# A change to a kernel

A Trainium2 kernel in raw Bass. Each change is traced through the code before it is run; then its result is given, and at the end why.

## The inputs

From the reference program:

~~~python
kernel_name = 'mk_seq_preln_d1_jaxref_r8_60cff7'
_drawn_inputs = setup_inputs
def setup_inputs(seed: int=0):
    np.random.seed(seed)
    _w = jnp.asarray
    def _L0_attn_setup():
        import jax, jax.numpy as jnp
        import numpy as np
        D_MODEL, D_STATE, BATCH, SEQ_LEN = (128, 64, 4, 512)
        key = jax.random.key(seed)
        k1, k2, k3, k4 = jax.random.split(key, 4)
        x = jax.random.normal(k1, (BATCH, SEQ_LEN, D_MODEL), dtype=jnp.float32)
        A = jax.random.normal(k2, (D_STATE, D_STATE), dtype=jnp.float32) * 0.01
        B = jax.random.normal(k3, (D_STATE, D_MODEL), dtype=jnp.float32) * 0.01
        C = jax.random.normal(k4, (D_MODEL, D_STATE), dtype=jnp.float32) * 0.01
        D = jnp.ones((D_MODEL,), dtype=jnp.float32)
        return {'x': x, 'A': A, 'B': B, 'C': C, 'D': D}
    _L0_attn_in = _L0_attn_setup()
    def _L0_ffn_setup():
        import jax, jax.numpy as jnp
        import numpy as np
        B, S, H, F, E = (1, 256, 128, 256, 8)
        def _swiglu(x, wg, wu, wd):
            return jax.nn.silu(x @ wg.T) * (x @ wu.T) @ wd.T
        key = jax.random.key(seed)
        ks = jax.random.split(key, 8)
        sc = 1.0 / np.sqrt(H)
        scf = 1.0 / np.sqrt(F)
        return {'hidden_states': jax.random.normal(ks[0], (B, S, H), jnp.float32), 'gate_w': jax.random.normal(ks[1], (E, H), jnp.float32) * sc, 'shared_gate': jax.random.normal(ks[2], (F, H), jnp.float32) * sc, 'shared_up': jax.random.normal(ks[3], (F, H), jnp.float32) * sc, 'shared_down': jax.random.normal(ks[4], (H, F), jnp.float32) * scf, 'r_gate': jax.random.normal(ks[5], (E, F, H), jnp.float32) * sc, 'r_up': jax.random.normal(ks[6], (E, F, H), jnp.float32) * sc, 'r_down': jax.random.normal(ks[7], (E, H, F), jnp.float32) * scf}
    _L0_ffn_in = _L0_ffn_setup()
    _d = {'L0_attn_x': _L0_attn_in['x'], 'L0_attn_A': _L0_attn_in['A'], 'L0_attn_B': _L0_attn_in['B'], 'L0_attn_C': _L0_attn_in['C'], 'L0_attn_D': _L0_attn_in['D'], 'L0_ffn_gate_w': _L0_ffn_in['gate_w'], 'L0_ffn_shared_gate': _L0_ffn_in['shared_gate'], 'L0_ffn_shared_up': _L0_ffn_in['shared_up'], 'L0_ffn_shared_down': _L0_ffn_in['shared_down'], 'L0_ffn_r_gate': _L0_ffn_in['r_gate'], 'L0_ffn_r_up': _L0_ffn_in['r_up'], 'L0_ffn_r_down': _L0_ffn_in['r_down']}
    _x0 = _d['L0_attn_x']
    _d['L0_attn_x'] = jax.random.normal(jax.random.fold_in(jax.random.key(seed), 1), (16, 512, 128), dtype=_x0.dtype)
    del _x0
    return _d
def setup_inputs(seed=0):
    import zlib
    import numpy as np
    out = dict(_drawn_inputs(seed))
    spreads = {'L0_attn_D': (1.0, 0.2)}
    factors = {'L0_attn_A': 35.827, 'L0_attn_B': 4.788, 'L0_attn_C': 4.686}
    for name, (base, spread) in spreads.items():
        noise = np.random.default_rng([zlib.crc32(name.encode()), seed]).standard_normal(out[name].shape)
        drawn = base * np.exp(spread * noise) if base else spread * noise
        out[name] = jnp.asarray(drawn.astype(out[name].dtype))
    for name, factor in factors.items():
        out[name] = (out[name] * factor).astype(out[name].dtype)
    return out
~~~

## The kernel

This version passes the check below. Parts that the changes do not touch are left out, as marked.

~~~python
from contextlib import ExitStack
import numpy as np
import concourse.bass as bass
from concourse import mybir
P = 128
F32 = mybir.dt.float32
F16 = mybir.dt.float16
I32 = mybir.dt.int32
ALU = mybir.AluOpType
ACT = mybir.ActivationFunctionType
AX = mybir.AxisListType.X
MAX_OF_PARTITIONS = bass.bass_isa.ReduceOp.max
SUB = 128
SH = 2
SLOTS = SUB * SH
ROW = 136
PITCH = 65
REGION = PITCH * P
BIG_EXPONENT = 0x7F800000
LN_EPS = 1e-5
X_SCALE = 256.0
W_SCALE = 1024.0
H_SCALE = 0.25
XRING = 8
XTRING = 4
HRING = 4
ROUTE = 5
def columns(widths):
    out, c0 = {}, 0
    for name, width in widths:
        out[name] = slice(c0, c0 + width)
        c0 += width
    return out, c0
def const_layout(E, PT, TILES):
    return columns((("identity", P), ("b_w", P // 2), ("c_w", P), ("a_col", 1), ("d_bc", P), ("router", E),
                    ("numbers", PT * E), ("segment", E * (PT + 1)), ("region", E), ("ones_e", E),
                    ("tile_no", TILES), ("partition", 1)))
def after(engine, semaphore, count):
    if count > 0:
        engine.wait_ge(semaphore, count)
def block_kernel(nc, x, weights, consts, tri_ones, token_ids, out):
    BATCH, SEQ, D = x.shape
    N = D // 2
    F = 2 * D
    EW = weights.shape[2] // F
    E = EW - 1
    FC = F // P
    T = BATCH * SEQ
    NT = T // P
    BT = SEQ // P
    PT = 2 * BT
    PAIRS = BATCH // 2
    BLOCKS = BATCH
    SUBS = NT + E
    TILES = SUBS // SH
    assert D == P and FC == 2 and SUBS % SH == 0 and SEQ == 512
    col, CW = const_layout(E, PT, SUBS)
    table = nc.dram_tensor("table", (E * REGION + E * P, ROW), F32, kind="Internal").ap()
    out_rows = out
    with ExitStack() as ctx:
        def sb(name, shape, dtype=F32):
            return ctx.enter_context(nc.sbuf_tensor(name, shape, dtype))
        def sem(name):
            return ctx.enter_context(nc.semaphore(name))
        x1 = sb("x1", [P, NT, D])
        rows = sb("rows", [P, NT, ROW])
        pads = sb("pads", [P, 2 * E, ROW])
        n2T_hi = sb("n2T_hi", [P, T], F16)
        n2T_lo = sb("n2T_lo", [P, T], F16)
        w_split = sb("w_split", [P, 3, EW, 2, F], F16)
        w_full = sb("w_full", [P, 3, EW * F])
        const = sb("const", [P, CW])
        tri = sb("tri", [P, P], F16)
        ones = sb("ones", [P, P], F16)
        ids = sb("ids", [P, NT + 2 * E], I32)
        router_split = sb("router_split", [P, 2, E], F16)
        eps1 = sb("eps1", [P, 1])
        eps2 = sb("eps2", [P, 1])
        w_max = sb("w_max", [P, 4])
        w_top = sb("w_top", [P, 4])
        w_pow = sb("w_pow", [P, 4])
        w_inv = sb("w_inv", [P, 4])
        w_mul = sb("w_mul", [P, 4])
        g_scale = sb("g_scale", [P, 1])
        l_scale = sb("l_scale", [P, 1])
        h_scale = sb("h_scale", [P, 1])
        o_scale = sb("o_scale", [P, 3])
# ... lines 88 to 90 left out
        r1 = sb("r1", [P, PT])
        n1 = sb("n1", [P, PT, D])
        n1T = [sb(f"n1T{b}", [P, SEQ]) for b in range(2)]
        z = sb("z", [P, PT, D])
# ... lines 95 to 99 left out
        nb2 = sb("nb2", [P, PT])
        top_logit = sb("top_logit", [P, NT])
        score = sb("score", [P, NT])
        is_top = sb("is_top", [P, PT, E])
        first_top = sb("first_top", [P, PT])
        one_hot = [sb(f"one_hot{k}", [P, E, PT + 1], F16) for k in range(2)]
        before = [sb(f"before{k}", [P, E, PT + 1], F16) for k in range(2)]
        picked = sb("picked", [P, PT, E])
        place = sb("place", [P, NT], I32)
        pad_place = sb("pad_place", [P, E], I32)
        tiles_f = sb("tiles_f", [P, E])
        tiles_i = sb("tiles_i", [P, E], I32)
        end_tile = sb("end_tile", [P, E])
        gain = sb("gain", [P, E])
        ended = sb("ended", [P, SUBS, E])
        tile_expert_f = sb("tile_expert_f", [P, SUBS])
        tile_weights = sb("tile_weights", [P, SUBS], I32)
        tile_rows_f = sb("tile_rows_f", [P, SUBS])
        tile_rows = sb("tile_rows", [P, SUBS], I32)
        silu = [n1T[0][:], n1T[1][:]]
        hid = [z[:, BT * c:BT * (c + 1), :].rearrange("p t d -> p (t d)") for c in range(2)]
        hid_hi = [sb(f"hid_hi{k}", [P, SEQ], F16) for k in range(HRING)]
        hid_lo = [sb(f"hid_lo{k}", [P, SEQ], F16) for k in range(HRING)]
        x_in = [w_full[:, 0, SH * ROW * k:SH * ROW * (k + 1)].rearrange("p (s r) -> p s r", s=SH) for k in range(XRING)]
        result = [w_full[:, 1, SLOTS * k:SLOTS * (k + 1)] for k in range(XRING)]
        xT_hi = [sb(f"xT_hi{k}", [P, SLOTS], F16) for k in range(XTRING)]
        xT_lo = [sb(f"xT_lo{k}", [P, SLOTS], F16) for k in range(XTRING)]
        bank = [ctx.enter_context(nc.psum_tensor(f"bank{k}", [P, 512], F32)) for k in range(8)]
        identity = const[:, col["identity"]]
        b_w = const[:, col["b_w"]]
        c_w = const[:, col["c_w"]]
        a_col = const[:, col["a_col"]]
        d_bc = const[:, col["d_bc"]]
        router_f = const[:, col["router"]]
        region_of = const[:, col["region"]]
        ones_e = const[:, col["ones_e"]]
        tile_no = const[:, col["tile_no"]]
        partition_no = const[:, col["partition"]]
        numbers = bank[7][:, 2 * PT * E:3 * PT * E].rearrange("p (t e) -> p t e", t=PT)
        segment = bank[7][:, 4 * PT * E:4 * PT * E + E * (PT + 1)]
        minus_mean = bank[3][:, 0:PT]
        s_const, s_tri, s_ids = sem("consts_loaded"), sem("tri_loaded"), sem("ids_loaded")
        s_x = [sem(f"x_loaded{q}") for q in range(PAIRS)]
        s_w = [sem(f"weights_loaded{k}") for k in range(3)]
        s_eps = sem("eps_set")
        s_rowset, s_padset, s_dummy = sem("row_ids_set"), sem("pads_set"), sem("dummy_rows_stored")
        s_parked = sem("psum_constants_set")
        s_rlo = sem("router_lo_ready")
        s_wmax, s_wtop, s_scale = sem("weight_max_ready"), sem("weight_top_ready"), sem("scale_steps")
        s_whi, s_wlo = sem("weights_hi"), sem("weights_lo")
        s_bn1, s_mv1, s_sd1, s_r1 = sem("stats1_done"), sem("mv1_ready"), sem("sd1_ready"), sem("r1_ready")
        s_n1, s_t1, s_n1T, s_bu = sem("n1_ready"), sem("n1_transposed"), sem("n1T_ready"), sem("bu_ready")
        s_h, s_y, s_zm, s_z, s_x1 = sem("h_ready"), sem("y_ready"), sem("d_n1_ready"), sem("z_ready"), sem("x1_ready")
        s_bn2, s_mv2, s_sd2 = sem("stats2_done"), sem("mv2_ready"), sem("sd2_ready")
        s_r2, s_nb2, s_n2 = sem("r2_steps"), sem("nb2_ready"), sem("n2_ready")
        s_t2, s_hi, s_lo = sem("n2_transposed"), sem("n2T_hi_ready"), sem("n2T_lo_ready")
        s_logit, s_route = sem("logits_ready"), sem("route_steps")
        s_carry, s_before = sem("carry_ready"), sem("before_ready")
        s_rank, s_picked, s_place = sem("ranks_ready"), sem("picked_ready"), sem("place_ready")
        s_score, s_xs = sem("score_ready"), sem("scaled_rows_ready")
        s_scattered = [sem(f"rows_scattered{k}") for k in range(4)]
        s_count, s_map = sem("expert_counts_ready"), sem("tile_map_steps")
        s_g, s_u, s_silu, s_hid = sem("sh_gate"), sem("sh_up"), sem("sh_silu"), sem("sh_hidden")
        s_hh, s_hl, s_o, s_base = sem("sh_hidden_hi"), sem("sh_hidden_lo"), sem("sh_down"), sem("sh_base")
        s_outb = sem("base_stored")
        s_xin = [sem(f"tile_loaded{k}") for k in range(XRING)]
        s_xt, s_xh, s_xl = sem("tile_transposed"), sem("tile_hi"), sem("tile_lo")
        r_g, r_u, r_silu, r_hid = sem("ro_gate"), sem("ro_up"), sem("ro_silu"), sem("ro_hidden")
        r_hh, r_hl, r_o, r_out = sem("ro_hidden_hi"), sem("ro_hidden_lo"), sem("ro_down"), sem("result_ready")
        s_stored = [sem(f"result_stored{k}") for k in range(XRING)]
        MAP = 12
        PADS_AT = 1
        GROUP = 2
        x_tiles = x.rearrange("b (t p) d -> p (b t) d", p=P)
        base_tiles = out_rows[0:T, :].rearrange("(n p) d -> p n d", p=P)
        block = ctx.enter_context(nc.Block())
        @block.sync
        def _(sp):
            def load_x(q):
                sp.dma_start(x1[:, PT * q:PT * (q + 1), :], x_tiles[:, PT * q:PT * (q + 1), :]).then_inc(s_x[q], 16)
            load_x(0)
            sp.dma_start(const[:], consts).then_inc(s_const, 16)
            load_x(1)
            sp.dma_start(tri[:], tri_ones[:, 0:P]).then_inc(s_tri, 16)
            sp.dma_start(ones[:], tri_ones[:, P:2 * P]).then_inc(s_tri, 16)
            sp.dma_start(ids[:], token_ids).then_inc(s_ids, 16)
            for k in range(3):
                sp.dma_start(w_full[:, k, :], weights[k]).then_inc(s_w[k], 16)
            for q in range(2, PAIRS):
                load_x(q)
            sp.wait_ge(s_padset, 2)
            sp.dma_start(table[E * REGION:, :].rearrange("(n p) r -> p n r", p=P), pads[:, E:2 * E, :]).then_inc(s_dummy, 16)
            def store_base(b):
                sp.wait_ge(s_base, b + 1)
                sp.dma_start(base_tiles[:, b * BT:(b + 1) * BT, :], x1[:, b * BT:(b + 1) * BT, :]).then_inc(s_outb, 16)
            row_reg = [nc.sync.alloc_register(f"row{s}") for s in range(SH)]
            def load_tile(j):
                k = j % XRING
                after(sp, s_stored[k], 16 * SH * (j // XRING))
                for s in range(SH):
                    nc.sync.reg_load(row_reg[s], tile_rows[0:1, SH * j + s:SH * j + s + 1])
                    row = nc.sync.snap(row_reg[s], min_val=0, max_val=E * REGION + (E - 1) * P)
                    sp.dma_start(x_in[k][:, s, :], table[bass.ds(row, P), :]).then_inc(s_xin[k], 16)
            for b in range(BLOCKS - 2):
                store_base(b)
            sp.wait_ge(s_wlo, 6)
            sp.wait_ge(s_map, MAP)
            sp.wait_ge(s_dummy, 16)
            for k in range(4):
                sp.wait_ge(s_scattered[k], 16 * (NT + E) // 4)
            for j in range(4):
                load_tile(j)
            for b in range(BLOCKS - 2, BLOCKS):
                store_base(b)
            for j in range(4, TILES):
                load_tile(j)
            sp.wait_ge(s_outb, 16 * BLOCKS)
            for k in range(XRING):
                sp.wait_ge(s_stored[k], 16 * SH * ((TILES - 1 - k) // XRING + 1))
        @block.tensor
        def _(pe):
            mm = nc.tensor.matmul
            def transpose_n1(q):
                for b in range(2):
                    pe.wait_ge(s_n1, q * 2 + b + 1)
                    after(pe, s_n1T, q * 2 + b)
                    for t in range(BT):
                        last = nc.tensor.transpose(bank[0][:, P * t:P * (t + 1)], n1[:, BT * b + t, :], identity)
                    last.then_inc(s_t1, 1)
            def bu(q):
                pe.wait_ge(s_n1T, q * 2 + 2)
                after(pe, s_h, q)
                for b in range(2):
                    last = mm(bank[2][N * b:N * (b + 1), :], b_w, n1T[b][:], start=True, stop=True)
                last.then_inc(s_bu, 1)
            def y(q):
                pe.wait_ge(s_h, q + 1)
                after(pe, s_x1, q * 2)
                after(pe, s_nb2, q)
                for t in range(BT):
                    for b in range(2):
                        last = mm(bank[3 + b][:, P * t:P * (t + 1)], h[N * b:N * (b + 1), P * t:P * (t + 1)],
                                  c_w[N * b:N * (b + 1), :], start=True, stop=True)
                last.then_inc(s_y, 1)
            def transpose_n2(q):
                for b in range(2):
                    pe.wait_ge(s_n2, q * 2 + b + 1)
                    after(pe, s_lo, q * 2 + (b - 1))
                    for t in range(BT):
                        i = q * PT + BT * b + t
                        last = nc.tensor.transpose(bank[5 + b][:, P * t:P * (t + 1)], rows[:, i, 0:D], identity)
                    last.then_inc(s_t2, 1)
# ... lines 252 to 265 left out
            def ranks(q):
                if q == 0:
                    pe.wait_ge(s_tri, 32)
                pe.wait_ge(s_before, q + 1)
                after(pe, s_picked, q)
                o = bank[1][:, 0:PT * E].rearrange("p (t e) -> p t e", t=PT)
                mm(o, tri[:], one_hot[q % 2][:, :, 1:PT + 1].rearrange("p e t -> p t e"), start=True, stop=False)
                mm(o, ones[:], before[q % 2][:, :, 0:PT].rearrange("p e t -> p t e"), start=False, stop=True).then_inc(s_rank, 1)
            def counts():
                pe.wait_ge(s_picked, PAIRS)
                mm(bank[1][:, 0:E], ones[:], before[(PAIRS - 1) % 2][:, :, PT], start=True, stop=True).then_inc(s_count, 1)
            def shared_gate_up(b):
                tok = slice(b * SEQ, (b + 1) * SEQ)
                for c in range(FC):
                    f = slice(P * c, P * (c + 1))
                    for kind, first_bank, used, done in ((0, 2, s_silu, s_g), (1, 4, s_hid, s_u)):
                        after(pe, used, b * FC + (c - FC + 1))
                        o = bank[first_bank + c][:]
                        mm(o, w_split[:, kind, 0, 0, f], n2T_hi[:, tok], start=True, stop=False)
                        mm(o, w_split[:, kind, 0, 0, f], n2T_lo[:, tok], start=False, stop=False)
                        mm(o, w_split[:, kind, 0, 1, f], n2T_hi[:, tok], start=False, stop=True).then_inc(done, 1)
            def shared_down(b):
                par = b % 2
# ... lines 289 to 300 left out
            def transpose_tile(j):
                pe.wait_ge(s_xin[j % XRING], 16 * SH * (j // XRING + 1))
                after(pe, s_xl, j - 1)
                for s in range(SH):
                    last = nc.tensor.transpose(bank[j % 2][:, P * s:P * (s + 1)], x_in[j % XRING][:, s, 0:D], identity)
                last.then_inc(s_xt, 1)
            w_flat = w_split[:].rearrange("p k e h f -> p (k e h f)")
            expert_reg = [[nc.tensor.alloc_register(f"expert{k}_{s}") for s in range(SH)] for k in range(3)]
            def load_expert(j):
                for s in range(SH):
                    nc.tensor.reg_load(expert_reg[j % 3][s], tile_weights[0:1, SH * j + s:SH * j + s + 1])
            def expert(j, s):
                return nc.tensor.snap(expert_reg[j % 3][s], min_val=0, max_val=E * 2 * F)
            def w_of(kind, e, part, c):
                return w_flat[:, bass.ds(e + ((kind * EW) * 2 + part) * F + P * c, P)]
            def routed_gate_up(j):
# ... lines 317 to 319 left out
                for kind, first_bank, used, done in ((0, 2, r_silu, r_g), (1, 4, r_hid, r_u)):
                    after(pe, used, j - 1)
                    for s, e in enumerate(experts):
                        slot = slice(SUB * s, SUB * (s + 1))
                        for c in range(FC):
# ... lines 325 to 327 left out
                            last = mm(o, w_of(kind, e, 1, c), xT_hi[k][:, slot], start=False, stop=True)
                    last.then_inc(done, 1)
            def routed_down(j):
                pe.wait_ge(r_hl, j + 1)
# ... lines 332 to 357 left out
            for b in range(BLOCKS + 1):
# ... lines 359 to 362 left out
                if b >= 1 and b < BLOCKS:
                    shared_down(b - 1)
            pe.wait_ge(s_map, MAP)
            pe.wait_ge(s_wlo, 6)
            load_expert(0)
# ... lines 368 to 370 left out
            pe.wait_ge(s_silu, BLOCKS * FC)
            pe.wait_ge(s_hid, BLOCKS * FC)
            for j in range(TILES + 2):
                if j + 2 < TILES:
# ... lines 375 to 384 left out
        def _(act):
            run = nc.scalar.activation
            def std1(q):
                act.wait_ge(s_mv1, q + 1)
                run(sd1[:], mv1[:, :, 1], ACT.Sqrt, bias=eps1[:, 0:1]).then_inc(s_sd1, 1)
            def std2(q):
                act.wait_ge(s_mv2, q + 1)
                run(sd2[:], mv2[:, :, 1], ACT.Sqrt, bias=eps2[:, 0:1], scale=X_SCALE ** -2).then_inc(s_sd2, 1)
            def copy_n1T(q):
                for b in range(2):
                    act.wait_ge(s_t1, q * 2 + b + 1)
                    after(act, s_bu, q)
                    run(n1T[b][:], bank[0][:], ACT.Copy).then_inc(s_n1T, 1)
            def norm2(q):
                act.wait_ge(s_nb2, q + 1)
                for t in range(PT):
                    i = q * PT + t
                    last = run(rows[:, i, 0:D], x1[:, i, :], ACT.Identity, bias=nb2[:, t:t + 1], scale=r2[:, t:t + 1])
                    if t % BT == BT - 1:
                        last.then_inc(s_n2, 1)
            def split_hi(q):
                for b in range(2):
                    act.wait_ge(s_t2, q * 2 + b + 1)
                    tok = slice((q * 2 + b) * SEQ, (q * 2 + b + 1) * SEQ)
                    run(n2T_hi[:, tok], bank[5 + b][:], ACT.Copy).then_inc(s_hi, 1)
            def scores(g):
                act.wait_ge(s_route, ROUTE * GROUP * (g + 1))
                of = slice(g * GROUP * PT, (g + 1) * GROUP * PT)
                run(score[:, of], top_logit[:, of], ACT.Sigmoid, scale=l_scale[:, 0:1]).then_inc(s_score, 1)
            def scaled_rows(q, tiles=range(PT)):
                act.wait_ge(s_score, q // GROUP + 1)
                act.wait_ge(s_t2, q * 2 + 2)
                for t in tiles:
                    i = q * PT + t
                    run(rows[:, i, 0:D], rows[:, i, 0:D], ACT.Copy, scale=score[:, i:i + 1]).then_inc(s_xs, 1)
            def router_hi():
                act.wait_ge(s_scale, 4)
                run(router_split[:, 0, :], router_f, ACT.Copy, scale=w_mul[:, 0:1]).then_inc(s_whi, 1)
            def weights_hi(k, experts):
                act.wait_ge(s_scale, 10)
                run(w_split[:, k, experts, 0, :], w_full[:, k, :].rearrange("p (e f) -> p e f", e=EW)[:, experts],
                    ACT.Copy, scale=w_mul[:, 1 + k:2 + k]).then_inc(s_whi, 1)
# ... lines 427 to 448 left out
            def shared_silu(s, c):
                act.wait_ge(s_g, s + 1)
                after(act, s_hid, s - 1)
                run(silu[c], bank[2 + c][:], ACT.Silu, scale=g_scale[:, 0:1]).then_inc(s_silu, 1)
            def shared_hi(s, c, b):
                act.wait_ge(s_hid, s + 1)
                after(act, s_o, b - 1)
                run(hid_hi[2 * (b % 2) + c][:], hid[c], ACT.Copy).then_inc(s_hh, 1)
            def tile_hi(j):
                act.wait_ge(s_xt, j + 1)
                after(act, r_u, j - XTRING + 1)
                run(xT_hi[j % XTRING][:], bank[j % 2][:, 0:SLOTS], ACT.Copy).then_inc(s_xh, 1)
            def routed_silu(j):
                act.wait_ge(r_g, j + 1)
                after(act, r_hid, j - 1)
                run(silu[j % 2], bank[2 + j % 2][:], ACT.Silu, scale=g_scale[:, 0:1]).then_inc(r_silu, 1)
            def routed_hi(j):
                act.wait_ge(r_hid, j + 1)
                after(act, r_o, j - HRING + 1)
                run(hid_hi[j % HRING][:], hid[j % 2], ACT.Copy).then_inc(r_hh, 1)
            def routed_result(j):
                k = j % XRING
                act.wait_ge(r_o, j + 1)
                after(act, s_stored[k], 16 * SH * (j // XRING))
                run(result[k], bank[6 + j % 2][:, 0:SLOTS], ACT.Copy, scale=o_scale[:, 0:1]).then_inc(r_out, 1)
            scores(PAIRS // GROUP - 1)
            for b in range(BLOCKS + 1):
# ... lines 476 to 481 left out
                if b < 4:
                    scaled_rows(PAIRS - 2 + b // 2, range(b % 2 * BT, b % 2 * BT + BT))
            act.wait_ge(s_hid, BLOCKS * FC)
            act.wait_ge(s_o, BLOCKS)
            act.wait_ge(s_wlo, 6)
            for j in range(-2, TILES + 2):
                if 0 <= j - 1 < TILES:
                    routed_hi(j - 1)
                if j + 2 < TILES:
                    tile_hi(j + 2)
                if 0 <= j < TILES:
                    routed_silu(j)
                if j >= 2:
                    routed_result(j - 2)
        @block.vector
        def _(dve):
            v = nc.vector
            def power_of_two(of, steps_before):
                v.tensor_scalar(w_top[:, of], w_top[:, of], 2.0 ** -60, None, ALU.max).then_inc(s_scale, 1)
                dve.wait_ge(s_scale, steps_before + 1)
                v.tensor_scalar(w_pow[:, of].bitcast(I32), w_top[:, of].bitcast(I32), BIG_EXPONENT, None,
                                ALU.bitwise_and).then_inc(s_scale, 1)
                dve.wait_ge(s_scale, steps_before + 2)
                v.reciprocal(w_inv[:, of], w_pow[:, of]).then_inc(s_scale, 1)
                dve.wait_ge(s_scale, steps_before + 3)
                v.tensor_scalar(w_mul[:, of], w_inv[:, of], W_SCALE, None, ALU.mult).then_inc(s_scale, 1)
            def norm1_stats(q):
                dve.wait_ge(s_x[q], 16)
                for t in range(PT):
                    last = v.bn_stats(stats1[:, t, :], x1[:, q * PT + t, :])
                last.then_inc(s_bn1, 1)
                dve.wait_ge(s_bn1, q + 1)
                after(dve, s_sd1, q)
                for t in range(PT):
                    last = v.bn_aggr(mv1[:, t, :], stats1[:, t, :])
                last.then_inc(s_mv1, 1)
            def norm1(q):
                dve.wait_ge(s_sd1, q + 1)
                v.reciprocal(r1[:], sd1[:]).then_inc(s_r1, 1)
                dve.wait_ge(s_r1, q + 1)
                after(dve, s_t1, q * 2)
                after(dve, s_z, q)
                for t in range(PT):
                    last = v.tensor_scalar(n1[:, t, :], x1[:, q * PT + t, :], mv1[:, t, 0:1], r1[:, t:t + 1],
                                           ALU.subtract, ALU.mult)
                    if t % BT == BT - 1:
                        last.then_inc(s_n1, 1)
            def scan(q):
                dve.wait_ge(s_bu, q + 1)
                after(dve, s_y, q)
                v.tensor_tensor_scan(h[:], a_col.to_broadcast([P, SEQ]), bank[2][:], 0.0,
                                     ALU.mult, ALU.add).then_inc(s_h, 1)
            def residual(q):
                dve.wait_ge(s_z, q + 1)
                dve.wait_ge(s_y, q + 1)
                for b in range(2):
                    own = x1[:, q * PT + b * BT:q * PT + (b + 1) * BT, :]
                    v.tensor_tensor(out=own, in0=bank[3 + b][:].rearrange("p (t d) -> p t d", t=BT),
                                    in1=z[:, BT * b:BT * (b + 1), :], op=ALU.add).then_inc(s_x1, 1)
                dve.wait_ge(s_x1, q * 2 + 2)
                for t in range(PT):
                    last = v.bn_stats(stats2[:, t, :], x1[:, q * PT + t, :])
                last.then_inc(s_bn2, 1)
                dve.wait_ge(s_bn2, q + 1)
                after(dve, s_sd2, q)
                for t in range(PT):
                    last = v.bn_aggr(mv2[:, t, :], stats2[:, t, :])
                last.then_inc(s_mv2, 1)
            def norm2_scales(q):
                dve.wait_ge(s_mv2, q + 1)
                v.tensor_scalar(minus_mean, mv2[:, :, 0], -1.0, None, ALU.mult).then_inc(s_r2, 1)
                dve.wait_ge(s_sd2, q + 1)
                after(dve, s_n2, q * 2)
                v.reciprocal(r2[:], sd2[:]).then_inc(s_r2, 1)
                dve.wait_ge(s_r2, 2 * q + 2)
                v.tensor_tensor(out=nb2[:], in0=minus_mean, in1=r2[:], op=ALU.mult).then_inc(s_nb2, 1)
            def split_lo(q):
                for b in range(2):
                    tok = slice((q * 2 + b) * SEQ, (q * 2 + b + 1) * SEQ)
                    dve.wait_ge(s_hi, q * 2 + b + 1)
                    v.tensor_tensor(out=n2T_lo[:, tok], in0=bank[5 + b][:], in1=n2T_hi[:, tok],
                                    op=ALU.subtract).then_inc(s_lo, 1)
            def route(q):
# ... lines 565 to 570 left out
                dve.wait_ge(s_route, step + 1)
                v.tensor_tensor(out=is_top[:], in0=lg, in1=tops[:, :, None].to_broadcast([P, PT, E]),
                                op=ALU.is_equal).then_inc(s_route, 1)
                dve.wait_ge(s_route, step + 2)
# ... lines 575 to 582 left out
                v.tensor_tensor_scan(before[q % 2][:].rearrange("p e t -> p (e t)"), segment,
                                     one_hot[q % 2][:].rearrange("p e t -> p (e t)"), 0.0,
                                     ALU.mult, ALU.add).then_inc(s_before, 1)
                if q + 1 < PAIRS:
                    dve.wait_ge(s_before, q + 1)
                    v.tensor_copy(one_hot[(q + 1) % 2][:, :, 0], before[q % 2][:, :, PT]).then_inc(s_carry, 1)
            def places(q):
                dve.wait_ge(s_rank, q + 1)
                v.tensor_tensor(out=picked[:], in0=bank[1][:, 0:PT * E].rearrange("p (t e) -> p t e", t=PT),
                                in1=one_hot[q % 2][:, :, 1:PT + 1].rearrange("p e t -> p t e"),
                                op=ALU.mult).then_inc(s_picked, 1)
                dve.wait_ge(s_picked, q + 1)
                with nc.allow_low_precision(reason="whole numbers below 2**17 converted on the write"):
                    v.tensor_reduce(place[:, q * PT:(q + 1) * PT], picked[:], AX, ALU.add).then_inc(s_place, 1)
            def router_top():
                dve.wait_ge(s_const, 16)
                v.tensor_reduce(w_max[:, 0:1], router_f, AX, ALU.max, apply_absolute_value=True).then_inc(s_wmax, 1)
                v.tensor_copy(numbers.rearrange("p t e -> p (t e)"), const[:, col["numbers"]]).then_inc(s_parked, 1)
                v.tensor_copy(segment, const[:, col["segment"]]).then_inc(s_parked, 1)
                v.tensor_scalar(one_hot[0][:, :, 0], region_of, 1.0 / P, None, ALU.mult).then_inc(s_carry, 1)
            def split_router():
                dve.wait_ge(s_wtop, 1)
                power_of_two(slice(0, 1), 0)
                dve.wait_ge(s_scale, 4)
                v.tensor_scalar(l_scale[:], w_pow[:, 0:1], 1.0 / (X_SCALE * W_SCALE), None, ALU.mult).then_inc(s_scale, 1)
                dve.wait_ge(s_whi, 1)
                v.scalar_tensor_tensor(out=router_split[:, 1, :], in0=router_f, scalar=w_mul[:, 0:1],
                                       in1=router_split[:, 0, :], op0=ALU.mult, op1=ALU.subtract).then_inc(s_rlo, 1)
            def weight_max(k):
                dve.wait_ge(s_w[k], 16)
                v.tensor_reduce(w_max[:, 1 + k:2 + k], w_full[:, k, :], AX, ALU.max,
                                apply_absolute_value=True).then_inc(s_wmax, 1)
# ... lines 615 to 624 left out
            def weights_lo(k, experts, hi_done):
                dve.wait_ge(s_whi, hi_done)
                v.scalar_tensor_tensor(out=w_split[:, k, experts, 1, :],
                                       in0=w_full[:, k, :].rearrange("p (e f) -> p e f", e=EW)[:, experts],
                                       scalar=w_mul[:, 1 + k:2 + k], in1=w_split[:, k, experts, 0, :],
                                       op0=ALU.mult, op1=ALU.subtract).then_inc(s_wlo, 1)
            v.memset(eps1[:], LN_EPS).then_inc(s_eps, 1)
            v.memset(eps2[:], LN_EPS * X_SCALE ** -2).then_inc(s_eps, 1)
            for p in range(-2, PAIRS + 3):
# ... lines 634 to 653 left out
                if p == 4:
                    for k in range(3):
                        weights_lo(k, slice(0, 1), 2 + k)
                if 5 <= p < 8:
                    weights_lo(p - 5, slice(1, EW), p)
                if 0 <= p - 2 < PAIRS:
                    places(p - 2)
                if 0 <= p - 1 < PAIRS:
                    route(p - 1)
            def tile_map():
                steps = [0]
                def ready(instruction):
                    instruction.then_inc(s_map, 1)
                    steps[0] += 1
                    dve.wait_ge(s_map, steps[0])
                dve.wait_ge(s_count, 1)
                ready(v.tensor_scalar(pad_place[:], bank[1][:, 0:E], partition_no, None, ALU.add))
                ready(v.tensor_tensor(out=tiles_f[:], in0=bank[1][:, 0:E], in1=region_of, op=ALU.subtract))
                ready(v.tensor_scalar(tiles_i[:], tiles_f[:], float(SUB - 1), None, ALU.add))
                ready(v.tensor_scalar(tiles_i[:], tiles_i[:], SUB.bit_length() - 1, None, ALU.arith_shift_right))
                ready(v.tensor_copy(tiles_f[:], tiles_i[:]))
                v.tensor_scalar(gain[:], tiles_f[:], -float(SUB), float(REGION), ALU.mult, ALU.add)
                ready(v.tensor_tensor_scan(end_tile[:], ones_e, tiles_f[:], 0.0, ALU.mult, ALU.add))
                ready(v.tensor_tensor(out=ended[:], in0=end_tile[:, None, :].to_broadcast([P, SUBS, E]),
                                      in1=tile_no[:, :, None].to_broadcast([P, SUBS, E]), op=ALU.is_le))
                ready(v.tensor_reduce(tile_expert_f[:], ended[:], AX, ALU.add))
                ready(v.tensor_tensor(out=ended[:], in0=ended[:], in1=gain[:, None, :].to_broadcast([P, SUBS, E]),
                                      op=ALU.mult))
                v.tensor_scalar(tile_expert_f[:], tile_expert_f[:], 1.0, float(E), ALU.add, ALU.min)
                ready(v.tensor_reduce(tile_rows_f[:], ended[:], AX, ALU.add))
                ready(v.scalar_tensor_tensor(out=tile_rows[:], in0=tile_no, scalar=float(SUB), in1=tile_rows_f[:],
                                             op0=ALU.mult, op1=ALU.add))
                ready(v.tensor_scalar(tile_weights[:], tile_expert_f[:], float(2 * F), None, ALU.mult))
                assert steps[0] == MAP
            def shared_hidden(s, c):
                dve.wait_ge(s_u, s + 1)
                dve.wait_ge(s_silu, s + 1)
                after(dve, s_hl, s - 1)
                v.scalar_tensor_tensor(out=hid[c], in0=bank[4 + c][:], scalar=h_scale[:, 0:1], in1=silu[c],
                                       op0=ALU.mult, op1=ALU.mult).then_inc(s_hid, 1)
            def shared_lo(s, c, b):
                par = b % 2
                dve.wait_ge(s_hh, s + 1)
                after(dve, s_o, b - 1)
                v.tensor_tensor(out=hid_lo[2 * par + c][:], in0=hid[c], in1=hid_hi[2 * par + c][:],
                                op=ALU.subtract).then_inc(s_hl, 1)
            def base(b):
                own = x1[:, b * BT:(b + 1) * BT, :]
                dve.wait_ge(s_o, b + 1)
                v.scalar_tensor_tensor(out=own, in0=bank[6 + b % 2][:].rearrange("p (t d) -> p t d", t=BT),
                                       scalar=o_scale[:, 0:1], in1=own, op0=ALU.mult, op1=ALU.add).then_inc(s_base, 1)
            dve.wait_ge(s_scale, 11)
            for b in range(BLOCKS + 1):
# ... lines 707 to 712 left out
                if b >= 1:
                    base(b - 1)
                if b == PADS_AT + 1:
                    tile_map()
            def tile_lo(j):
                dve.wait_ge(s_xh, j + 1)
                after(dve, r_u, j - XTRING + 1)
                v.tensor_tensor(out=xT_lo[j % XTRING][:], in0=bank[j % 2][:, 0:SLOTS], in1=xT_hi[j % XTRING][:],
                                op=ALU.subtract).then_inc(s_xl, 1)
            def routed_hidden(j):
                dve.wait_ge(r_u, j + 1)
                dve.wait_ge(r_silu, j + 1)
                after(dve, r_hh, j - 1)
                v.scalar_tensor_tensor(out=hid[j % 2], in0=bank[4 + j % 2][:], scalar=h_scale[:, 0:1], in1=silu[j % 2],
                                       op0=ALU.mult, op1=ALU.mult).then_inc(r_hid, 1)
            def routed_lo(j):
                k = j % HRING
                dve.wait_ge(r_hh, j + 1)
                after(dve, r_o, j - HRING + 1)
                v.tensor_tensor(out=hid_lo[k][:], in0=hid[j % 2], in1=hid_hi[k][:], op=ALU.subtract).then_inc(r_hl, 1)
            dve.wait_ge(s_hh, BLOCKS * FC)
            dve.wait_ge(s_o, BLOCKS)
            for j in range(-2, TILES + 1):
                if 0 <= j - 1 < TILES:
                    routed_lo(j - 1)
                if j + 2 < TILES:
                    tile_lo(j + 2)
                if 0 <= j < TILES:
                    routed_hidden(j)
        @block.gpsimd
        def _(pool):
            g = nc.gpsimd
            def weight_top(of, n):
                pool.wait_ge(s_wmax, n)
                g.partition_all_reduce(w_top[:, of], w_max[:, of], P, MAX_OF_PARTITIONS).then_inc(s_wtop, 1)
            def skip_and_input(q):
                pool.wait_ge(s_n1, q * 2 + 2)
                after(pool, s_x1, q * 2)
                g.tensor_tensor(out=z[:], in0=n1[:], in1=d_bc[:, None, :].to_broadcast([P, PT, D]),
                                op=ALU.mult).then_inc(s_zm, 1)
                pool.wait_ge(s_zm, q + 1)
                g.tensor_tensor(out=z[:], in0=z[:], in1=x1[:, q * PT:(q + 1) * PT, :], op=ALU.add).then_inc(s_z, 1)
            def scatter_row(i):
                pool.wait_ge(s_place, i // PT + 1)
                pool.wait_ge(s_xs, i + 1)
                g.indirect_dma_start(table[:, :], bass.IndirectOffsetOnAxis(ap=place[:, i:i + 1], axis=0),
                                     rows[:, i, :], None).then_inc(s_scattered[i % 4], 16)
            g.memset(rows[:, :, D:ROW], 0.0).then_inc(s_rowset, 1)
            g.memset(pads[:], 0.0).then_inc(s_rowset, 1)
            pool.wait_ge(s_const, 16)
            weight_top(slice(0, 1), 1)
            skip_and_input(0)
            pool.wait_ge(s_ids, 16)
            pool.wait_ge(s_rowset, 2)
            g.tensor_copy(rows[:, :, D].bitcast(I32), ids[:, 0:NT]).then_inc(s_padset, 1)
            g.tensor_copy(pads[:, :, D].bitcast(I32), ids[:, NT:NT + 2 * E]).then_inc(s_padset, 1)
            done = 0
            for q in range(1, PAIRS):
                skip_and_input(q)
                if q == 2:
                    weight_top(slice(1, 4), 4)
                if q >= 5:
                    pool.wait_ge(s_padset, 2)
                    for i in range(done, done + 6):
                        scatter_row(i)
                    done += 6
            for i in range(done, NT):
                scatter_row(i)
            pool.wait_ge(s_map, 1)
            for e in range(E):
                g.indirect_dma_start(table[:, :], bass.IndirectOffsetOnAxis(ap=pad_place[:, e:e + 1], axis=0),
                                     pads[:, e, :], None).then_inc(s_scattered[e % 4], 16)
            def scatter_result(j):
                k = j % XRING
                pool.wait_ge(r_out, j + 1)
                for s in range(SH):
                    g.indirect_dma_start(out_rows[:, :],
                                         bass.IndirectOffsetOnAxis(ap=x_in[k][:, s, D:D + 1].bitcast(I32), axis=0),
                                         result[k][:, SUB * s:SUB * (s + 1)], None,
                                         compute_op=ALU.add).then_inc(s_stored[k], 16)
            pool.wait_ge(s_outb, 16 * BLOCKS)
            for j in range(TILES):
                scatter_result(j)
            for k in range(XRING):
                pool.wait_ge(s_stored[k], 16 * SH * ((TILES - 1 - k) // XRING + 1))
def kernel(L0_attn_x, L0_attn_A, L0_attn_B, L0_attn_C, L0_attn_D, L0_ffn_gate_w, L0_ffn_shared_gate,
           L0_ffn_shared_up, L0_ffn_shared_down, L0_ffn_r_gate, L0_ffn_r_up, L0_ffn_r_down):
    import concourse.bacc as bacc
    from concourse.bass_utils import run_bass_kernel_spmd
    x = np.ascontiguousarray(L0_attn_x)
    BATCH, SEQ, D = x.shape
    tokens = BATCH * SEQ
    E = L0_ffn_gate_w.shape[0]
    F = L0_ffn_shared_gate.shape[0]
    def with_shared(shared, routed):
        return np.concatenate([np.asarray(shared)[None], np.asarray(routed)], axis=0)
    gate = with_shared(L0_ffn_shared_gate, L0_ffn_r_gate).transpose(2, 0, 1).reshape(D, -1)
    up = with_shared(L0_ffn_shared_up, L0_ffn_r_up).transpose(2, 0, 1).reshape(D, -1)
    down = with_shared(L0_ffn_shared_down, L0_ffn_r_down).reshape(E + 1, D, F // P, P).transpose(3, 0, 2, 1).reshape(P, -1)
    token_tiles = tokens // P
    subs = token_tiles + E
    pair_tiles = 2 * SEQ // P
    col, width = const_layout(E, pair_tiles, subs)
    segment = np.ones((E, pair_tiles + 1), np.float32)
    segment[:, 0] = 0.0
    cT = np.asarray(L0_attn_C).T
    consts = np.zeros((P, width), np.float32)
    for name, value in (
            ("identity", np.eye(P)), ("b_w", np.asarray(L0_attn_B).T), ("c_w", np.concatenate([cT, cT], axis=0)),
            ("a_col", np.tile(np.diagonal(np.asarray(L0_attn_A)), 2)[:, None]), ("d_bc", np.asarray(L0_attn_D)[None]),
            ("router", np.asarray(L0_ffn_gate_w).T), ("numbers", np.tile(np.arange(E) - E, pair_tiles)[None]),
            ("segment", segment.reshape(1, -1)), ("region", (np.arange(E) * REGION)[None]), ("ones_e", np.ones((1, E))),
            ("tile_no", np.arange(subs)[None]), ("partition", np.arange(P)[:, None])):
        consts[:, col[name]] = value
    earlier = np.triu(np.ones((P, P), np.float16), 1)
    token_ids = (np.arange(token_tiles + 2 * E)[None, :] * P + np.arange(P)[:, None]).astype(np.int32)
    arrays = {
        "x": x,
        "weights": np.ascontiguousarray(np.stack([gate, up, down])),
        "consts": consts,
        "tri_ones": np.concatenate([earlier, np.ones((P, P), np.float16)], axis=1),
        "token_ids": token_ids,
    }
    nc = bacc.Bacc("TRN2", target_bir_lowering=False, num_devices=1)
    args = {n: nc.dram_tensor(f"in_{n}", a.shape, mybir.dt.from_np(a.dtype), kind="ExternalInput").ap()
            for n, a in arrays.items()}
    out = nc.dram_tensor("out", (tokens + 2 * E * P, D), F32, kind="ExternalOutput").ap()
    block_kernel(nc, **args, out=out)
    result = run_bass_kernel_spmd(nc, [{f"in_{n}": a for n, a in arrays.items()}], core_ids=[0])
    return result.results[0]["out"][:tokens].reshape(BATCH, SEQ, D)
~~~

## The check

Each version is built for the chip and then run in the instruction-level simulator with its race detector on. The run must end, and the outputs must be finite and agree with the reference within bounds. A version can fail by a data race, a semaphore race, a deadlock, NaN or inf, wrong values, a read of memory that it has not written, or a refusal by the build. The simulator fills memory that was never written with NaN and refuses most reads of bytes that still belong to an earlier tile.

## Change 1, to the kernel above

~~~diff
--- before.py
+++ after.py
@@ -34,11 +34,11 @@
 def const_layout(E, PT, TILES):
     return columns((("identity", P), ("b_w", P // 2), ("c_w", P), ("a_col", 1), ("d_bc", P), ("router", E),
                     ("numbers", PT * E), ("segment", E * (PT + 1)), ("region", E), ("ones_e", E),
-                    ("tile_no", TILES), ("partition", 1)))
+                    ("tile_no", TILES)))
 def after(engine, semaphore, count):
     if count > 0:
         engine.wait_ge(semaphore, count)
-def block_kernel(nc, x, weights, consts, tri_ones, token_ids, out):
+def block_kernel(nc, x, weights, consts, tri_ones, token_ids, pads, out):
     BATCH, SEQ, D = x.shape
     N = D // 2
     F = 2 * D
@@ -64,7 +64,6 @@
             return ctx.enter_context(nc.semaphore(name))
         x1 = sb("x1", [P, NT, D])
         rows = sb("rows", [P, NT, ROW])
-        pads = sb("pads", [P, 2 * E, ROW])
         n2T_hi = sb("n2T_hi", [P, T], F16)
         n2T_lo = sb("n2T_lo", [P, T], F16)
         w_split = sb("w_split", [P, 3, EW, 2, F], F16)
@@ -72,7 +71,7 @@
         const = sb("const", [P, CW])
         tri = sb("tri", [P, P], F16)
         ones = sb("ones", [P, P], F16)
-        ids = sb("ids", [P, NT + 2 * E], I32)
+        ids = sb("ids", [P, NT], I32)
         router_split = sb("router_split", [P, 2, E], F16)
         eps1 = sb("eps1", [P, 1])
         eps2 = sb("eps2", [P, 1])
@@ -134,7 +133,6 @@
         region_of = const[:, col["region"]]
         ones_e = const[:, col["ones_e"]]
         tile_no = const[:, col["tile_no"]]
-        partition_no = const[:, col["partition"]]
         numbers = bank[7][:, 2 * PT * E:3 * PT * E].rearrange("p (t e) -> p t e", t=PT)
         segment = bank[7][:, 4 * PT * E:4 * PT * E + E * (PT + 1)]
         minus_mean = bank[3][:, 0:PT]
@@ -142,7 +140,8 @@
         s_x = [sem(f"x_loaded{q}") for q in range(PAIRS)]
         s_w = [sem(f"weights_loaded{k}") for k in range(3)]
         s_eps = sem("eps_set")
-        s_rowset, s_padset, s_dummy = sem("row_ids_set"), sem("pads_set"), sem("dummy_rows_stored")
+        s_rowset, s_idset, s_dummy = sem("rows_cleared"), sem("row_ids_set"), sem("dummy_rows_stored")
+        s_padded = sem("pads_stored")
         s_parked = sem("psum_constants_set")
         s_rlo = sem("router_lo_ready")
         s_wmax, s_wtop, s_scale = sem("weight_max_ready"), sem("weight_top_ready"), sem("scale_steps")
@@ -187,8 +186,7 @@
                 sp.dma_start(w_full[:, k, :], weights[k]).then_inc(s_w[k], 16)
             for q in range(2, PAIRS):
                 load_x(q)
-            sp.wait_ge(s_padset, 2)
-            sp.dma_start(table[E * REGION:, :].rearrange("(n p) r -> p n r", p=P), pads[:, E:2 * E, :]).then_inc(s_dummy, 16)
+            sp.dma_start(table[E * REGION:, :], pads[E * P:, :]).then_inc(s_dummy, 16)
             def store_base(b):
                 sp.wait_ge(s_base, b + 1)
                 sp.dma_start(base_tiles[:, b * BT:(b + 1) * BT, :], x1[:, b * BT:(b + 1) * BT, :]).then_inc(s_outb, 16)
@@ -200,13 +198,23 @@
                     nc.sync.reg_load(row_reg[s], tile_rows[0:1, SH * j + s:SH * j + s + 1])
                     row = nc.sync.snap(row_reg[s], min_val=0, max_val=E * REGION + (E - 1) * P)
                     sp.dma_start(x_in[k][:, s, :], table[bass.ds(row, P), :]).then_inc(s_xin[k], 16)
+            def store_pads(e):
+                reg = row_reg[e % SH]
+                nc.sync.reg_load(reg, pad_place[0:1, e:e + 1])
+                row = nc.sync.snap(reg, min_val=0, max_val=E * REGION - P)
+                sp.dma_start(table[bass.ds(row, P), :], pads[e * P:(e + 1) * P, :]).then_inc(s_padded, 16)
             for b in range(BLOCKS - 2):
                 store_base(b)
+                if b == PADS_AT + 2:
+                    sp.wait_ge(s_map, 1)
+                    for e in range(E):
+                        store_pads(e)
             sp.wait_ge(s_wlo, 6)
             sp.wait_ge(s_map, MAP)
             sp.wait_ge(s_dummy, 16)
+            sp.wait_ge(s_padded, 16 * E)
             for k in range(4):
-                sp.wait_ge(s_scattered[k], 16 * (NT + E) // 4)
+                sp.wait_ge(s_scattered[k], 16 * NT // 4)
             for j in range(4):
                 load_tile(j)
             for b in range(BLOCKS - 2, BLOCKS):
@@ -520,7 +528,7 @@
                 v.reciprocal(r1[:], sd1[:]).then_inc(s_r1, 1)
                 dve.wait_ge(s_r1, q + 1)
                 after(dve, s_t1, q * 2)
-                after(dve, s_z, q)
+                after(dve, s_z, 4 * q)
                 for t in range(PT):
                     last = v.tensor_scalar(n1[:, t, :], x1[:, q * PT + t, :], mv1[:, t, 0:1], r1[:, t:t + 1],
                                            ALU.subtract, ALU.mult)
@@ -532,7 +540,7 @@
                 v.tensor_tensor_scan(h[:], a_col.to_broadcast([P, SEQ]), bank[2][:], 0.0,
                                      ALU.mult, ALU.add).then_inc(s_h, 1)
             def residual(q):
-                dve.wait_ge(s_z, q + 1)
+                dve.wait_ge(s_z, 4 * (q + 1))
                 dve.wait_ge(s_y, q + 1)
                 for b in range(2):
                     own = x1[:, q * PT + b * BT:q * PT + (b + 1) * BT, :]
@@ -667,7 +675,7 @@
                     steps[0] += 1
                     dve.wait_ge(s_map, steps[0])
                 dve.wait_ge(s_count, 1)
-                ready(v.tensor_scalar(pad_place[:], bank[1][:, 0:E], partition_no, None, ALU.add))
+                ready(v.tensor_copy(pad_place[:], bank[1][:, 0:E]))
                 ready(v.tensor_tensor(out=tiles_f[:], in0=bank[1][:, 0:E], in1=region_of, op=ALU.subtract))
                 ready(v.tensor_scalar(tiles_i[:], tiles_f[:], float(SUB - 1), None, ALU.add))
                 ready(v.tensor_scalar(tiles_i[:], tiles_i[:], SUB.bit_length() - 1, None, ALU.arith_shift_right))
@@ -745,43 +753,52 @@
             def weight_top(of, n):
                 pool.wait_ge(s_wmax, n)
                 g.partition_all_reduce(w_top[:, of], w_max[:, of], P, MAX_OF_PARTITIONS).then_inc(s_wtop, 1)
-            def skip_and_input(q):
-                pool.wait_ge(s_n1, q * 2 + 2)
+            ZP = 4
+            ZT = PT // ZP
+            def skip_part(q, c):
+                own = slice(c * ZT, (c + 1) * ZT)
+                pool.wait_ge(s_n1, q * 2 + 1 + c * ZT // BT)
                 after(pool, s_x1, q * 2)
-                g.tensor_tensor(out=z[:], in0=n1[:], in1=d_bc[:, None, :].to_broadcast([P, PT, D]),
+                g.tensor_tensor(out=z[:, own, :], in0=n1[:, own, :], in1=d_bc[:, None, :].to_broadcast([P, ZT, D]),
                                 op=ALU.mult).then_inc(s_zm, 1)
-                pool.wait_ge(s_zm, q + 1)
-                g.tensor_tensor(out=z[:], in0=z[:], in1=x1[:, q * PT:(q + 1) * PT, :], op=ALU.add).then_inc(s_z, 1)
+            def input_part(q, c):
+                own = slice(c * ZT, (c + 1) * ZT)
+                pool.wait_ge(s_zm, q * ZP + c + 1)
+                g.tensor_tensor(out=z[:, own, :], in0=z[:, own, :], in1=x1[:, q * PT + c * ZT:q * PT + (c + 1) * ZT, :],
+                                op=ALU.add).then_inc(s_z, 1)
+            def skip_and_input(q, scatters=0, first=0):
+                for c in range(ZP):
+                    skip_part(q, c)
+                    if 2 * c < scatters:
+                        scatter_row(first + 2 * c)
+                    input_part(q, c)
+                    if 2 * c + 1 < scatters:
+                        scatter_row(first + 2 * c + 1)
             def scatter_row(i):
                 pool.wait_ge(s_place, i // PT + 1)
                 pool.wait_ge(s_xs, i + 1)
                 g.indirect_dma_start(table[:, :], bass.IndirectOffsetOnAxis(ap=place[:, i:i + 1], axis=0),
                                      rows[:, i, :], None).then_inc(s_scattered[i % 4], 16)
             g.memset(rows[:, :, D:ROW], 0.0).then_inc(s_rowset, 1)
-            g.memset(pads[:], 0.0).then_inc(s_rowset, 1)
             pool.wait_ge(s_const, 16)
             weight_top(slice(0, 1), 1)
             skip_and_input(0)
             pool.wait_ge(s_ids, 16)
-            pool.wait_ge(s_rowset, 2)
-            g.tensor_copy(rows[:, :, D].bitcast(I32), ids[:, 0:NT]).then_inc(s_padset, 1)
-            g.tensor_copy(pads[:, :, D].bitcast(I32), ids[:, NT:NT + 2 * E]).then_inc(s_padset, 1)
+            pool.wait_ge(s_rowset, 1)
+            g.tensor_copy(rows[:, :, D].bitcast(I32), ids[:]).then_inc(s_idset, 1)
             done = 0
+            pool.wait_ge(s_idset, 1)
             for q in range(1, PAIRS):
-                skip_and_input(q)
+                scatters = PT if q >= 5 else 0
+                skip_and_input(q, scatters, done)
+                done += scatters
                 if q == 2:
                     weight_top(slice(1, 4), 4)
-                if q >= 5:
-                    pool.wait_ge(s_padset, 2)
-                    for i in range(done, done + 6):
-                        scatter_row(i)
-                    done += 6
             for i in range(done, NT):
+                paced = i - done - PT
+                if paced >= 0:
+                    pool.wait_ge(s_hid, paced + 1)
                 scatter_row(i)
-            pool.wait_ge(s_map, 1)
-            for e in range(E):
-                g.indirect_dma_start(table[:, :], bass.IndirectOffsetOnAxis(ap=pad_place[:, e:e + 1], axis=0),
-                                     pads[:, e, :], None).then_inc(s_scattered[e % 4], 16)
             def scatter_result(j):
                 k = j % XRING
                 pool.wait_ge(r_out, j + 1)
@@ -822,16 +839,19 @@
             ("a_col", np.tile(np.diagonal(np.asarray(L0_attn_A)), 2)[:, None]), ("d_bc", np.asarray(L0_attn_D)[None]),
             ("router", np.asarray(L0_ffn_gate_w).T), ("numbers", np.tile(np.arange(E) - E, pair_tiles)[None]),
             ("segment", segment.reshape(1, -1)), ("region", (np.arange(E) * REGION)[None]), ("ones_e", np.ones((1, E))),
-            ("tile_no", np.arange(subs)[None]), ("partition", np.arange(P)[:, None])):
+            ("tile_no", np.arange(subs)[None])):
         consts[:, col[name]] = value
     earlier = np.triu(np.ones((P, P), np.float16), 1)
-    token_ids = (np.arange(token_tiles + 2 * E)[None, :] * P + np.arange(P)[:, None]).astype(np.int32)
+    token_ids = (np.arange(token_tiles)[None, :] * P + np.arange(P)[:, None]).astype(np.int32)
+    pads = np.zeros((2 * E * P, ROW), np.float32)
+    pads.view(np.int32)[:, P] = tokens + np.arange(len(pads))
     arrays = {
         "x": x,
         "weights": np.ascontiguousarray(np.stack([gate, up, down])),
         "consts": consts,
         "tri_ones": np.concatenate([earlier, np.ones((P, P), np.float16)], axis=1),
         "token_ids": token_ids,
+        "pads": pads,
     }
     nc = bacc.Bacc("TRN2", target_bir_lowering=False, num_devices=1)
     args = {n: nc.dram_tensor(f"in_{n}", a.shape, mybir.dt.from_np(a.dtype), kind="ExternalInput").ap()
~~~

### Trace

1. Hunks in order.
- `const_layout`: drops the last column, `partition`; `block_kernel` gains a DRAM operand `pads`.
- SBUF `pads` is removed; `ids` shrinks to `[P, NT]`; `partition_no` is removed.
- Semaphores: `s_padset` becomes `s_idset`; `s_padded` is added.
- SP: the dummy store now comes from DRAM; `store_pads` is added inside the `store_base` loop; the final waits change.
- DVE: `s_z` thresholds are multiplied by 4; `pad_place` becomes a `tensor_copy`.
- Pool: `skip_and_input` is cut into 4 parts with scatters between them; the pads memset, copy and scatters go; the tail scatters are paced by `s_hid`.
- Host: `token_ids` is narrower; a `pads` array is added.

2. Sizes. T = 16·512 = 8192, NT = 64, BT = 4, PT = 8, PAIRS = 8, BLOCKS = 16, E = 8, SUBS = 72, TILES = 36, REGION = 65·128 = 8320. SBUF falls by 16·136·4 bytes per partition and a little more, so space is no issue. One more semaphore brings the printed total to about 100.

3. Constants. `partition` was last in the layout, so no other column moves. The host uses the same `const_layout(E, pair_tiles, subs)`, with `subs` = 72 matching `SUBS`. The printed reader of `partition_no`, the old `pad_place`, is replaced. `ids` is `[P, 64]` and the host array is `[128, 64]`, so the shapes agree.

4. Pad contents. The old SBUF pads held id (NT+e)·128+p in column D for tile e. The new array holds `tokens + np.arange(len(pads))`, so row e·128+p carries 8192+e·128+p, the same number. Column `P` is 128 = D. Remaining columns are zero. Ids reach 8192+2047 = 10239, and `out` has 8192+2048 rows. As fp32 bits these are tiny denormals moved by DMA, not NaN.

5. Dummy store. `table[E * REGION:, :]` has E·P = 1024 rows and `pads[E * P:, :]` has 1024 rows of 136. The source is an input, so no earlier wait is required. The destination starts at row 66560, above every region, so it meets no scatter. Loads follow `sp.wait_ge(s_dummy, 16)`.

6. Pad addresses. `counts()` yields region base plus count, because `one_hot[0][:, :, 0]` is seeded with region/128 and summed over 128 partitions. Formerly partition p added p; now the base row alone is stored and the DMA covers 128 rows. Partition 0 holds the base, which `pad_place[0:1, e:e + 1]` reads. The largest value is 7·8320+8192 = 66432, exactly the `max_val` of `E * REGION - P`; the last row is 66559. The float-to-int copy from PSUM on DVE is exact for whole numbers of this size.

7. Does the register read see written bytes? The copy is the first `ready`, so `s_map` reaches 1 when it completes, and SP has `sp.wait_ge(s_map, 1)` before the first `reg_load`. Nothing later writes `pad_place`. `row_reg` exists before `store_pads` is called. Trips e = 0, 1, 2 reload registers 0, 1, 0, each followed by its own `snap`, as `load_tile` does for 36 trips.

8. Could SP block itself? The branch runs at b = 3, inside `range(14)`. `tile_map` is issued on DVE at b = `PADS_AT + 1` = 2, before `base(3)` at loop trip 4, which `store_base(3)` already awaited. `tile_map` waits for `s_count`, which depends on routing and on loads that SP issued earlier, not on anything SP issues from this branch on. The wait is already met there.

9. Can pad stores collide with row scatters, which may still be in flight? Expert e's rows go to base+rank with rank < count; the pads go to base+count through base+count+127. Even with count 8192 the pads end at the region's edge. The bytes are disjoint. The old dummy store was likewise unordered with the scatters, so the footprint judged is that of real addresses. `s_padded` receives 8·16 = 128 and is waited once at `16 * E`, so only all eight meet it.

10. Scatter totals. 64 scatters over four semaphores give 16 each, 256. `16 * NT // 4` = 256. The pad scatters no longer add, and the expression no longer includes E.

11. `s_z` counts. Each pair now makes four increments. `norm1(q)` waits 4q before overwriting `n1`: at q = 1 that is 4, all parts of pair 0. `residual(q)` waits 4(q+1): 32 at q = 7, the final total. The printed consumers are both converted.

12. Pool parts. ZT = 2; `c * ZT // BT` is 0, 0, 1, 1, so parts 0 and 1 need half 0 of `n1` (2q+1) and parts 2 and 3 need half 1 (2q+2). `after(pool, s_x1, q * 2)` protects `z` from the previous residual. The add waits `s_zm >= 4q + c + 1`: 1 at the start, 32 at the end. Every part is covered, slices 0–1 to 6–7, and the `d_bc` broadcast has the matching `[P, ZT, D]`.

13. Row ids. `rows[:, :, D:ROW]` is memset with `s_rowset` 1; the copy waits 1 and `s_ids`; `pool.wait_ge(s_idset, 1)` stands before the loop and thus before every scatter. The removed waits on `s_padset` protected SBUF pads and these ids; the first is gone and the second is replaced.

14. Can a scatter inside `skip_and_input` deadlock? At q = 5 `scatter_row(0)` now precedes `input_part(5, 0)`, so `residual(5)` depends on rows 0–6, hence on `scaled_rows(0)` and `places(0)`. At q = 6 it is rows up to 14, and at q = 7 up to 22, hence pair 2. On DVE `route(1)` is issued at p = 2, `route(3)` at p = 4 and `places(2)` at p = 4, all earlier than p = 5.
The deciding ACT loop lies in the left-out lines 427 to 448, so whether `scaled_rows(0)` is issued before ACT work that needs `residual(5)` is not printed.

15. What bounds it? In the passing code `skip_and_input(6)` already sits behind rows 0–5, and pair 7 behind rows up to 11, so ACT issues pairs 0 and 1 before work needing those. The change tightens that by one pair for 0 and asks pair 2 before `residual(7)`. The printed tail leaves only `scores(3)` and pairs 6 and 7 after the loop, so pairs 0–5 are done within it. A slot of about p = q+3 would put pair 0 at 3 and pair 2 at 5, ahead of residuals 5 and 7. No printed line shows a cycle.

16. Tail scatters. `done` = 24, so rows 24–31 are unpaced, row 32 waits `s_hid >= 1` and row 63 waits 32. The maximum of `s_hid` is BLOCKS·FC = 32. `shared_hidden` waits on up, silu and `s_hl`, none of which needs a tail scatter. ACT issues the remaining scaled rows at b < 4. SP's tile loads come later, and `s_hid` reaches 32 without them. No cycle arises.

17. Weighing. Addresses, counts and waits agree wherever printed. The riskiest new access is the register-addressed pad store beside in-flight scatters, closed by base+count lying above every rank and by `sp.wait_ge(s_padded, 16 * E)`. The riskiest order is step 14's, where the unseen ACT loop leaves some room for a deadlock. The forecast is a pass.

Verdict before the run: it passes the check (chance of passing: 82 in 100).

### Result

The version passed the check. It also gave the right result on a Trainium2 chip.

## Why change 1 passed

A near version failed with a data race:

~~~text
RaceCondition: Single-core race (core 0)
READ(out) without proper synchronization with prior op WRITE(out) that updates result_stored5 to 128, but this READ only waited on result_stored5 >= 96. Both are SDMA packets (numbered per (queue, engine) ring, over the whole run, in the order their producers registered them): prior is packet #123 on SWDGE queue 0 (qPoolDynamic) engine 5; current is packet #130 on SWDGE queue 0 (qPoolDynamic) engine 12: different SDMA engines of one queue, and nothing but a waited semaphore orders packets across engines. Remedy: wait the earlier DMA's semaphore before issuing the later one, or keep every packe [cut]
[cut]
~~~

From that version to this one (the hunks that bear on the fault; 4 others are left out):

~~~diff
--- before.py
+++ after.py
@@ -188,7 +187,5 @@
             for q in range(2, PAIRS):
                 load_x(q)
-            sp.wait_ge(s_padset, 2)
-            sp.dma_start(table[E * REGION:, :].rearrange("(n p) r -> p n r", p=P),
-                         pads[:, 0:1, :].to_broadcast([P, E, ROW])).then_inc(s_dummy, 16)
+            sp.dma_start(table[E * REGION:, :], pads[E * P:, :]).then_inc(s_dummy, 16)
             def store_base(b):
                 sp.wait_ge(s_base, b + 1)
@@ -206,5 +203,5 @@
                 nc.sync.reg_load(reg, pad_place[0:1, e:e + 1])
                 row = nc.sync.snap(reg, min_val=0, max_val=E * REGION - P)
-                sp.dma_start(table[bass.ds(row, P), :], pads[:, 0, :]).then_inc(s_padded, 16)
+                sp.dma_start(table[bass.ds(row, P), :], pads[e * P:(e + 1) * P, :]).then_inc(s_padded, 16)
             for b in range(BLOCKS - 2):
                 store_base(b)
@@ -784,14 +781,12 @@
                                      rows[:, i, :], None).then_inc(s_scattered[i % 4], 16)
             g.memset(rows[:, :, D:ROW], 0.0).then_inc(s_rowset, 1)
-            g.memset(pads[:], 0.0).then_inc(s_rowset, 1)
             pool.wait_ge(s_const, 16)
             weight_top(slice(0, 1), 1)
             skip_and_input(0)
             pool.wait_ge(s_ids, 16)
-            pool.wait_ge(s_rowset, 2)
-            g.tensor_copy(rows[:, :, D].bitcast(I32), ids[:, 0:NT]).then_inc(s_padset, 1)
-            g.tensor_copy(pads[:, :, D].bitcast(I32), ids[:, NT:NT + SH]).then_inc(s_padset, 1)
+            pool.wait_ge(s_rowset, 1)
+            g.tensor_copy(rows[:, :, D].bitcast(I32), ids[:]).then_inc(s_idset, 1)
             done = 0
-            pool.wait_ge(s_padset, 2)
+            pool.wait_ge(s_idset, 1)
             for q in range(1, PAIRS):
                 scatters = PT if q >= 5 else 0
@@ -848,5 +843,7 @@
         consts[:, col[name]] = value
     earlier = np.triu(np.ones((P, P), np.float16), 1)
-    token_ids = (np.arange(token_tiles + SH)[None, :] * P + np.arange(P)[:, None]).astype(np.int32)
+    token_ids = (np.arange(token_tiles)[None, :] * P + np.arange(P)[:, None]).astype(np.int32)
+    pads = np.zeros((2 * E * P, ROW), np.float32)
+    pads.view(np.int32)[:, P] = tokens + np.arange(len(pads))
     arrays = {
         "x": x,
@@ -855,9 +852,10 @@
         "tri_ones": np.concatenate([earlier, np.ones((P, P), np.float16)], axis=1),
         "token_ids": token_ids,
+        "pads": pads,
     }
     nc = bacc.Bacc("TRN2", target_bir_lowering=False, num_devices=1)
     args = {n: nc.dram_tensor(f"in_{n}", a.shape, mybir.dt.from_np(a.dtype), kind="ExternalInput").ap()
             for n, a in arrays.items()}
-    out = nc.dram_tensor("out", (tokens + SH * P, D), F32, kind="ExternalOutput").ap()
+    out = nc.dram_tensor("out", (tokens + 2 * E * P, D), F32, kind="ExternalOutput").ap()
     block_kernel(nc, **args, out=out)
     result = run_bass_kernel_spmd(nc, [{f"in_{n}": a for n, a in arrays.items()}], core_ids=[0])
~~~

The weak place is the accumulating scatter. `scatter_result` issues two `compute_op=ALU.add` DMAs per tile and waits only `r_out` before each tile. Earlier additions need not have landed: `routed_result` waits `s_stored[k]` only eight tiles back. The kernel is safe only if no two of these DMAs that can be in flight together add into the same `out` row. The Trainium skill states the rule: an accumulate reads its destination and writes it later, with nothing holding the bytes in between.

Real token ids are unique. Padding ids stay unique through `pads.view(np.int32)[:, P] = tokens + np.arange(len(pads))`, `pads[e * P:(e + 1) * P, :]` for expert e, and `pads[E * P:, :]` for the dummy rows: 8192 to 10239.

The near version stored `pads[:, 0, :]` for every expert and broadcast `pads[:, 0:1, :]` to all dummy rows, so every padding row carried an id from 8192 to 8319. Its message fits: the prior write takes `result_stored5` to 128. At 32 per tile, that is the second DMA of tile 29. The read was ordered only after 96, which is tile 21. The reader is likely a later tile's padding or dummy rows; the message does not name its tile.

The trace in hindsight. The forecast was right. Step 4 decided it: it computes the id of each pad row, 8192+e·128+p, finds it equal to the earlier version's, and bounds the ids at 10239. It never says why uniqueness matters: `scatter_result`'s overlapping additions are not examined, and step 17 names the pad store into `table` as the riskiest access instead. Steps 14 and 15 rested on the left-out ACT loop and a guessed slot of "about p = q+3"; the result settles that no deadlock occurs in the simulated run. Step 9 leaned on the old dummy store for how the checker sees footprints; the pass settles that doubt for the checker.

To carry over. When a change alters the ids in padding rows that feed accumulating indirect DMAs, check that ids are unique across all such DMAs in flight, or that a semaphore wait separates them, even where the target rows are discarded.
